# A change to a kernel

A Trainium2 kernel in raw Bass. Each change is traced through the code before it is run; then its result is given, and at the end why.

## The inputs

The reference program's inputs, by name, type and shape:

~~~text
L0_attn_x: float32 [4, 1024, 128]
L0_attn_time_decay: float32 [1, 1, 128]
L0_attn_time_first: float32 [1, 1, 128]
L0_attn_time_mix_k: float32 [1, 1, 128]
L0_attn_time_mix_v: float32 [1, 1, 128]
L0_attn_time_mix_r: float32 [1, 1, 128]
L0_attn_Wk: float32 [128, 128]
L0_attn_Wv: float32 [128, 128]
L0_attn_Wr: float32 [128, 128]
L0_attn_Wo: float32 [128, 128]
L0_ffn_w_gate: int32 [384, 128]
L0_ffn_w_up: int32 [384, 128]
L0_ffn_w_down: int32 [128, 384]
L1_attn_Wq: float32 [128, 128]
L1_attn_bq: float32 [128]
L1_attn_Wk: float32 [128, 128]
L1_attn_bk: float32 [128]
L1_attn_Wv: float32 [128, 128]
L1_attn_bv: float32 [128]
L1_attn_Wo: float32 [128, 128]
L1_attn_bo: float32 [128]
L1_ffn_ln_gamma: float32 [128]
L1_ffn_ln_beta: float32 [128]
L1_ffn_abel_w: float32 [128, 128]
L1_ffn_abel_b: float32 [128]
L1_ffn_moe_gate_w: float32 [128, 8]
L1_ffn_moe_gate_b: float32 [8]
L1_ffn_ew1: float32 [8, 128, 256]
L1_ffn_eb1: float32 [8, 256]
L1_ffn_ew2: float32 [8, 256, 128]
L1_ffn_eb2: float32 [8, 128]
L1_ffn_gens: float32 [3, 128, 128]
L1_ffn_gc_w: float32 [256, 1]
L1_ffn_gc_b: float32 [1]
~~~

## The kernel

This version passes the check below. Parts that the changes do not touch are left out, as marked.

~~~python
from contextlib import ExitStack
import concourse.bass as bass
from concourse import mybir
ALU = mybir.AluOpType
ACT = mybir.ActivationFunctionType
F32 = mybir.dt.float32
F16 = mybir.dt.float16
BF16 = mybir.dt.bfloat16
I32 = mybir.dt.int32
U32 = mybir.dt.uint32
AX = mybir.AxisListType
RMAX = bass.bass_isa.ReduceOp.max
P = 128
TILES = 4
# ... lines 15 to 17 left out
QSCALE = 1.0 / 127.0
WS = 64.0
# ... lines 20 to 27 left out
    before = [v for v in range(u) if MM1_BANK[v] == MM1_BANK[u]]
# ... lines 29 to 31 left out
def after(eng, sem, count):
    if isinstance(count, int) and count <= 0:
        return
    eng.wait_ge(sem, count)
# ... lines 36 to 40 left out
    def __init__(self, eng, sem, per_chunk=0):
        self.eng, self.sem, self.per_chunk = eng, sem, per_chunk
# ... lines 43 to 45 left out
    def link(self, instruction, wait=None):
# ... lines 47 to 87 left out
    def take(self, dims, dt=F32, parts=P):
        n = 1
        for d in dims:
            n *= d
        words = n if dt not in (F16, BF16) else n // 2
        view = self.whole[0:parts, self.used:self.used + words]
        self.used += words
        assert self.used <= self.whole.shape[1], self.used
        if dt != F32:
            view = view.bitcast(dt)
        if len(dims) == 2:
            view = view.rearrange("p (a b) -> p a b", a=dims[0])
        if len(dims) == 3:
            view = view.rearrange("p (a b c) -> p a b c", a=dims[0], b=dims[1])
        return view
def macaron_kernel(nc, ins, out):
    B, T, C = ins["L0_attn_x"].shape
    TOK = B * T
    NCH = TOK // CH
    NT = TOK // P
    HB = ins["L0_ffn_w_gate"].shape[0] // P
    E, _, EH = ins["L1_ffn_ew1"].shape
    EB = EH // P
    NU = E * EB
# ... lines 112 to 114 left out
    with ctx:
# ... lines 116 to 118 left out
        def sem(name):
            return ctx.enter_context(nc.semaphore(name))
        psum = ctx.enter_context(nc.psum_tensor("bank", [P, 8 * CH], F32))
        bank = [psum[:, i * CH:(i + 1) * CH] for i in range(8)]
        X = sb("X", [P, NT * P])
        ident = sb("ident", [P, P])
# ... lines 125 to 144 left out
        ew2hi = sb("ew2hi", [P, NU, P], F16)
        ew2lo = sb("ew2lo", [P, NU, P], F16)
        abhi = sb("abhi", [P, P], F16)
        ablo = sb("ablo", [P, P], F16)
        ebw = sb("ebw", [P, P])
# ... lines 150 to 190 left out
        f0.hlo = a.take([2 * HB, CH], F16)
# ... lines 192 to 215 left out
        sm = Buffers()
        sm.wi = a.take([3, HB * P], I32)
        sm.wf = a.take([3, HB * P])
        sm.wa = a.take([4, P])
        sm.ew1 = a.take([NU, P])
        sm.ew2 = a.take([NU, P])
        sm.ab = a.take([P])
        sm.eb2 = a.take([P], parts=E)
        sm.eb2T = a.take([E])
        sm.G = a.take([NROT, P])
        sm.GT = a.take([NROT, P])
        sm.rr = a.take([NROT, 2 * P])
        sm.ident3 = a.take([NROT, P])
        sm.MT = a.take([P])
        sm.R = a.take([P])
        sm.blkT = a.take([NU // TILES, CH])
        sm.bias = a.take([CH], parts=3)
        sm.bias_left = a.take([2, CH], parts=3)
        sm.bias_part = a.take([3, CH], BF16, parts=3)
        sm.bias_row = a.take([3, CH], parts=3)
        a = Arena(arena)
        mo = Buffers()
        mo.xn = a.take([CH])
        mo.xhi = a.take([2, CH], F16)
        mo.xlo = a.take([2, CH], F16)
        mo.wB = a.take([2, E, CH])
        mo.hw = a.take([4, CH])
        mo.hhi = a.take([8, CH], F16)
        mo.hlo = a.take([8, CH], F16)
        mo.ab = a.take([2, CH])
        mo.dm = a.take([CH])
        mo.r = a.take([CH])
        mo.lgs = a.take([TILES, E])
        mo.top = a.take([TILES, E])
        mo.topi = a.take([TILES, E], U32)
        mo.topf = a.take([TILES, E])
        mo.dtop = a.take([TILES])
        mo.th = a.take([TILES])
# ... lines 254 to 260 stand in the diff
        fl.qk = a.take([2, 2 * CH])
        fl.v = a.take([3, CH])
# ... lines 263 to 281 left out
        fl.oT = a.take([CH])
        fl.qqT = a.take([2, CH])
# ... lines 284 to 289 stand in the diff
        S0.w_ffn0 = sem("setup_w_ffn0")
        S0.w_attn0 = sem("setup_w_attn0")
        S0.w_moe = sem("setup_w_moe")
        S0.w_gens = sem("setup_w_gens")
        S0.w_flow = sem("setup_w_flow")
        S0.consts = sem("setup_consts")
        S0.pool = sem("setup_pool")
        S0.loop_pe = sem("setup_loop_pe")
        S0.pair = sem("setup_pair")
        S0.cast = sem("setup_cast")
        S0.trf = sem("setup_trf")
        S0.f0hi = sem("setup_f0hi")
        S0.decay = sem("setup_decay")
        S0.rest = sem("setup_rest")
        S0.e1hi = sem("setup_e1hi")
        S0.folds = sem("setup_folds")
        S0.small = sem("setup_small")
        S0.small2 = sem("setup_small2")
        S0.eb2T = sem("setup_eb2T")
        S0.g = sem("setup_g")
        S0.eye = sem("setup_eye")
        S0.w_ew2 = sem("setup_w_ew2")
        S0.var0 = sem("setup_var0")
        S0.f0lo = sem("setup_f0lo")
        S0.rots = sem("setup_rots")
        S0.gtp = sem("setup_gtp")
        S0.gt = sem("setup_gt")
        S0.rot = sem("setup_rot")
        S0.hp = sem("setup_hp")
        S0.mtp = sem("setup_mtp")
        S0.mt = sem("setup_mt")
        S0.ft = sem("setup_ft")
        S0.fT = sem("setup_fT")
        S0.fm = sem("setup_fm")
        S0.fhi = sem("setup_fhi")
        S0.flo = sem("setup_flo")
        S0.bias = S0.pool
        S0.bias_rows = sem("setup_bias_rows")
        S0.place = sem("setup_place")
# ... lines 329 to 335 left out
        FF = Semaphores()
        FF.z = sem("ffn_z")
        FF.tr = sem("ffn_tr")
        FF.x = sem("ffn_x")
        FF.xhi = sem("ffn_xhi")
        FF.xlo = sem("ffn_xlo")
        FF.gu = sem("ffn_gu")
        FF.sg = sem("ffn_sg")
        FF.h = sem("ffn_h")
        FF.hhi = sem("ffn_hhi")
        FF.hlo = sem("ffn_hlo")
        FF.down_mm = sem("ffn_down_mm")
        FF.y = sem("ffn_y")
        FF.down = sem("ffn_down")
        TM = Semaphores()
        TM.z = sem("mix_z")
        TM.tr = sem("mix_tr")
# ... lines 353 to 371 left out
        MO = Semaphores()
        MO.z = sem("moe_z")
        MO.tr = sem("moe_tr")
        MO.x = sem("moe_x")
        MO.own = sem("moe_own")
        MO.xhi = sem("moe_xhi")
        MO.xlo = sem("moe_xlo")
        MO.xn = sem("moe_xn")
        MO.logits = sem("moe_logits")
        MO.dtop = sem("moe_dtop")
        MO.th = sem("moe_th")
        MO.wpair = sem("moe_wpair")
        MO.wpT = sem("moe_wpT")
        MO.wT = sem("moe_wT")
        MO.abel_mm = sem("moe_abel_mm")
        MO.abel = sem("moe_abel")
# ... lines 388 to 393 stand in the diff
        MO.hlo = sem("moe_hlo")
        MO.mm2 = sem("moe_mm2")
        MO.dm = sem("moe_dm")
        MO.gate = sem("moe_gate")
        MO.tg = sem("moe_tg")
        MO.zadd = sem("moe_zadd")
        MO.m = sem("moe_m")
        MO.r = sem("moe_r")
        MO.rT = sem("moe_rT")
        FL = Semaphores()
        FL.z = sem("flow_z")
        FL.tr = sem("flow_tr")
# ... lines 406 to 448 left out
        FOLD = Buffers()
        FOLD.m, FOLD.turn, FOLD.small, FOLD.out, FOLD.row = 0, (1, 2, 3, 4), 7, (5, 6), 7
        CREDIT = 1
        def wait_apart(eng, sem, count, word=0):
# ... lines 453 to 460 left out
        def stages(eng, ffn0, mixing, experts, flow, ahead, products=False):
# ... lines 462 to 467 left out
            if products:
                eng.wait_ge(FF.down, NCH)
            else:
                eng.wait_ge(FF.x, NCH + CREDIT)
# ... lines 472 to 479 left out
            if products:
                eng.wait_ge(FF.down, 2 * NCH)
            else:
                eng.wait_ge(FF.x, 2 * NCH + CREDIT)
            eng.wait_ge(S0.flo, NU // TILES + 1)
            eng.wait_ge(S0.fhi, NU // TILES + 1)
# ... lines 486 to 502 left out
        wrows = nc.dram_tensor("wrows", [2, E, CH], F32).ap()
# ... lines 504 to 507 left out
        def _(sp):
            sp.dma_start(sm.G, ins["L1_ffn_gens"].rearrange("r p c -> p r c")).then_inc(S0.w_gens, 16)
# ... lines 510 to 512 left out
            sp.dma_start(sm.wi[:, 2, :], ins["L0_ffn_w_down"]).then_inc(S0.w_ffn0, 16)
            sp.dma_start(X3[:, 0:TILES, :], x_tiles[:, 0:TILES, :]).then_inc(S0.x_first, 16)
            for k, name in enumerate(("Wk", "Wv", "Wr", "Wo")):
                sp.dma_start(sm.wa[:, k, :], ins[f"L0_attn_{name}"]).then_inc(S0.w_attn0, 16)
# ... lines 517 to 523 left out
            for half in (slice(0, NU // 2), slice(NU // 2, NU)):
                sp.dma_start(sm.ew2[:, half, :], ew2_rows[:, half, :]).then_inc(S0.w_ew2, 16)
# ... lines 526 to 539 left out
            for dst, src in moe_loads:
                sp.dma_start(dst, src).then_inc(S0.w_moe, 16)
            for k, name in enumerate(("Wq", "Wk", "Wv", "Wo")):
                sp.dma_start(fw[:, k, :], ins[f"L1_attn_{name}"]).then_inc(S0.w_flow, 16)
            for k, name in enumerate(("bq", "bk", "bv", "bo")):
                for r in range(3):
                    sp.dma_start(sm.bias[r:r + 1, k * P:(k + 1) * P],
                                 ins[f"L1_attn_{name}"].rearrange("(o c) -> o c", o=1)).then_inc(S0.w_flow, 16)
            def routes(c):
# ... lines 549 to 560 stand in the diff
            for c in range(NCH):
                routes(c)
# ... lines 563 to 569 left out
            sp.wait_ge(stored, 16 * NCH)
        @block.gpsimd
        def _(pool):
            def setup():
                pool.memset(ident[:, :], 0.0).then_inc(S0.pool, 1)
                pool.memset(sm.ident3, 0.0).then_inc(S0.pool, 1)
                pool.wait_ge(S0.pool, 1)
                pool.affine_select(out=ident[:, :], in_=ident[:, :], compare_op=ALU.not_equal, fill=1.0, base=0,
# ... lines 578 to 584 left out
                pool.memset(ebw[:, :], 0.0).then_inc(S0.consts, 1)
# ... lines 586 to 632 left out
            def rstd_part(S, number, n):
                def link(instruction):
                    norm_chain.link(instruction)
                split = NCH - LATE[number]
                parts = ((0, 1), (1, 2), (2, split), (split, NCH)) if number != 5 else ((0, 1), (1, 2), (2, 4), (4, 8))
                part = lambda whole: chunk_cols(whole[:, :], slice(*parts[n]), number if number in STRIDED else 0)
                h = part(neghalf)
                if S is MO:
                    link(pool.tensor_tensor(part(rr), part(v2), h, ALU.pow))
                    link(pool.tensor_tensor(part(nbias2), part(nmean), part(rr), ALU.mult))
                else:
                    link(pool.tensor_tensor(part(veps), part(var), part(eps), ALU.add))
                    link(pool.tensor_tensor(part(rstd), part(veps), h, ALU.pow))
                    link(pool.tensor_tensor(part(nbias), part(nmean), part(rstd), ALU.mult))
                pool.memset(pool_spare[:, :], 0.0).then_inc(LN.rstd, 1)
            def keep_part(number, chunks):
# ... lines 649 to 652 left out
                link(pool.tensor_tensor(part(rstd), part(veps), part(neghalf), ALU.pow))
                link(pool.tensor_tensor(part(nbias), part(nmean), part(rstd), ALU.mult))
# ... lines 655 to 669 stand in the diff
                        pool.memset(fl.cum1, FLOW_EPS).then_inc(S.init, 1)
                        pool.memset(fl.cum2, FLOW_EPS).then_inc(S.init, 1)
                    rstd_part(S, number, n)
# ... lines 673 to 678 left out
                if number == 3:
                    pool.wait_ge(S0.small2, 1)
# ... lines 681 to 696 stand in the diff
                def step(i, p, far, lead, mid, lag):
                    o = p * CH
                    if mid:
# ... lines 700 to 710 left out
                            pool.wait_ge(S.sr, i + 1)
                            pool.tensor_tensor(tm.ns, tm.num, tm.sr[:, p, :], ALU.mult).then_inc(S.num, 1)
# ... lines 713 to 719 stand in the diff
                deep_pipeline(pool, first, NCH, step)
            def experts(S, first, number):
                def step(i, p, lead, mid, lag):
                    def low(u):
                        pool.wait_ge(S.hhi, NU * i + u + 1)
                        pool.tensor_tensor(mo.hlo[:, u % 8, :], mo.hw[:, u % 4, :], mo.hhi[:, u % 8, :],
                                           ALU.subtract).then_inc(S.hlo, 1)
                    for u in range(NU):
# ... lines 728 to 769 left out
        def _(act):
            A = act.activation
            def setup():
                act.wait_ge(S0.gtp, 1)
                A(sm.GT.rearrange("p a b -> p (a b)"), bank[6][:, 0:NROT * P], ACT.Copy).then_inc(S0.gt, 1)
                for k in range(3):
                    act.wait_ge(S0.trf, k + 1)
                    A(f0hi[:, k, :], bank[k][:, 0:HB * P], ACT.Copy).then_inc(S0.f0hi, 1)
# ... lines 778 to 785 left out
                normalise(0, 0, FF.z, 0, 1)
                for r in range(NROT):
                    act.wait_ge(S0.gtp, r + 2)
                    A(sm.rr[:, r, P:2 * P], bank[5 + r][:, P:2 * P], ACT.Copy).then_inc(S0.gt, 1)
                act.wait_ge(FF.tr, 1)
                A(f0.xhi[:, 0, :], bank[0][:, :], ACT.Copy).then_inc(FF.xhi, 1)
                act.wait_ge(S0.w_moe, 16 * N_MOE)
                act.wait_ge(S0.folds, 1)
                A(ew1hi[:, :, :], sm.ew1, ACT.Identity, scale=gamma_s[:, 0:1]).then_inc(S0.e1hi, 1)
                A(abhi[:, :], sm.ab, ACT.Identity, scale=gamma_s[:, 0:1]).then_inc(S0.e1hi, 1)
            def fold_a():
                act.wait_ge(S0.small, 1)
                A(sm.eb2T, bank[FOLD.m][:, 0:E], ACT.Copy).then_inc(S0.eb2T, 1)
                for g in range(NU // TILES):
                    act.wait_ge(S0.ft, g + 1)
                    A(sm.blkT[:, g, :], bank[FOLD.turn[g]][:, :], ACT.Copy).then_inc(S0.fT, 1)
                    if g == 0:
                        act.wait_ge(S0.mtp, 1)
                        A(sm.MT, bank[FOLD.m][:, 0:P], ACT.Copy).then_inc(S0.mt, 1)
                    if g == 1:
                        act.wait_ge(S0.mtp, 2)
                        A(sm.R, bank[FOLD.m][:, 0:P], ACT.Copy).then_inc(S0.mt, 1)
            def fold_b(blocks):
# ... lines 809 to 817 stand in the diff
                A(ebw[0:E, :], bank[FOLD.small][0:E, P:2 * P], ACT.Copy, scale=WS).then_inc(S0.fhi, 1)
            def normalise(c, zp, sem, first, number, tiles=range(TILES)):
                scale, bias = (rr, nbias2) if number in (4, 6) else (rstd, nbias)
                parts = (1, 2, 3, 4) if number == 5 else (1, 2, 4)
                if tiles[0] == 0 and isinstance(c, int) and c < first + len(parts):
                    act.wait_ge(LN.rstd, 4 * (number - 1) + parts[c - first])
                for t in tiles:
                    tile = tile_of(c - first, t, number)
                    last = A(Z[:, zp, t * P:(t + 1) * P], X[:, bass.ds(tile * P, P)], ACT.Identity,
                             bias=bias[:, bass.ds(tile, 1)], scale=scale[:, bass.ds(tile, 1)])
# ... lines 828 to 832 left out
            def ffn0(S, first, number):
                def step(i, p, lead, mid, lag):
                    def low(j):
                        act.wait_ge(S.h, HB * i + j + 1)
                        A(f0.hhi[:, HB * p + j, :], f0.h[:, (HB * p + j) % 2, :], ACT.Copy).then_inc(S.hhi, 1)
                    for j in range(HB):
                        if lead and mid and j == HB - 1:
                            act.wait_ge(S.tr, i + 2)
                            A(f0.xhi[:, 1 - p, :], bank[0][:, :], ACT.Copy).then_inc(S.xhi, 1)
                        if mid and not lead and j > 1:
                            low(j - 1)
                        if mid:
                            act.wait_ge(S.gu, HB * i + j + 1)
                            A(f0.sg[:, (HB * p + j) % 2, :], bank[1 + (HB * p + j) % 2][:, :], ACT.Silu,
                              scale=QSCALE).then_inc(S.sg, 1)
# ... lines 848 to 851 left out
                        if lag and j == 1:
                            act.wait_ge(S.down_mm, i)
                            A(f0.y, bank[5][:, :], ACT.Copy).then_inc(S.y, 1)
                        if lead and not mid and j == HB - 1:
# ... lines 856 to 862 stand in the diff
                        fold_b((2, 3))
# ... lines 864 to 866 left out
            def mixing(S, first, number):
                def step(i, p, far, lead, mid, lag):
                    n = 1 - p
                    def decays(m):
                        act.wait_ge(S.d, 2 * (i + 1) + m + 1)
                        for k, sign in enumerate((-1.0, 1.0) if m == 0 else (1.0, -1.0)):
                            A(tm.rl[:, 2 * m + k, :], tm.d[:, m, :], ACT.Relu, scale=sign).then_inc(S.rl, 1)
# ... lines 874 to 876 left out
                        A(tm.ex[:, 4 * n + 2 * m:4 * n + 2 * m + 2, :], tm.rl[:, 2 * m:2 * m + 2, :], ACT.Exp,
                          scale=-1.0).then_inc(S.ex, 1)
                    if far and lead:
                        normalise(i + 2, p, S.z, first, number)
                    if lead:
                        act.preload_act_table_set("natural_log_exp_and_others")
                        decays(0)
                    if far:
                        act.wait_ge(S.tr, i + 3)
                        after(act, S.kv, 3 * (i + 2))
                        o = 1 + p * CH
                        A(tm.XN[:, o:o + CH], bank[0][:, :], ACT.Copy).then_inc(S.xn, 1)
                    if lead:
# ... lines 890 to 895 stand in the diff
                        act.wait_ge(S.dex, 2 * i + 1)
                        A(tm.r0, tm.lnd, ACT.Exp, scale=-1.0).then_inc(S.dex, 1)
# ... lines 898 to 903 left out
            def experts(S, first, number):
                def step(i, p, lead, mid, lag, onward):
                    def high(c, u):
                        act.wait_ge(S.hw, NU * c + u + 1)
                        after(act, S.mm2, NU * c + u - 7)
                        A(mo.hhi[:, u % 8, :], mo.hw[:, u % 4, :], ACT.Copy).then_inc(S.hhi, 1)
                    def copies(i):
                        act.wait_ge(S.tr, i + 2)
                        A(mo.xn, bank[6][:, :], ACT.Copy).then_inc(S.xn, 1)
                        A(mo.xhi[:, 1 - p, :], bank[6][:, :], ACT.Copy).then_inc(S.xhi, 1)
                    for u in range(NU):
                        if mid:
                            act.wait_ge(S.mm1, NU * i + u + 1)
                            A(bank[MM1_BANK[u]][:, :], bank[MM1_BANK[u]][:, :], ACT.Gelu, scale=1.0 / WS,
# ... lines 918 to 926 left out
                        if lag and u == 9:
                            act.wait_ge(S.gate, i)
                            A(bank[6][:, :], bank[6][:, :], ACT.Tanh, scale=0.5, bias=gcbh[:, :]).then_inc(S.tg, 1)
                        if lead and u == 6:
                            act.wait_ge(S.dtop, i + 2)
                            A(mo.th, mo.dtop, ACT.Tanh, scale=0.5).then_inc(S.th, 1)
# ... lines 933 to 941 left out
            def flow(S, first, number):
                def turned_output(c):
                    act.wait_ge(S.oTp, c + 1)
                    after(act, S.out, c)
                    A(fl.oT, bank[4], ACT.Copy).then_inc(S.oT, 1)
# ... lines 947 to 953 left out
                def value_copy(a):
# ... lines 955 to 957 left out
                    A(fl.v[:, a % 3, :], bank[0], ACT.Copy).then_inc(S.v, 1)
                for i in range(-1, NCH + 1):
# ... lines 960 to 963 left out
                    if a < NCH:
                        act.wait_ge(S.tr, a + 1)
                        after(act, S.vp, a)
                        A(fl.xT, bank[1], ACT.Copy).then_inc(S.xT, 1)
                    if i == 0:
                        gates(a)
                    if now:
                        act.preload_act_table_set("natural_log_exp_and_others")
                        act.wait_ge(S.pr2, b + 1)
                        A(fl.cum2, psum[:, 3 * CH:5 * CH], ACT.Copy).then_inc(S.snap2, 1)
# ... lines 974 to 984 left out
                    if now:
                        act.wait_ge(S.rc, b + 1)
                        A(fl.cum3, bank[3][:, 0:TILES * HEADS], ACT.Copy).then_inc(S.snap3, 1)
                    if a + 1 < NCH:
                        normalise(a + 1, (a + 1) % 2, S.z, first, number)
                    if a < NCH:
                        act.wait_ge(S.pr, a + 1)
                        A(fl.cum1, psum[:, CH:3 * CH], ACT.Copy).then_inc(S.snap1, 1)
                    if now:
                        act.wait_ge(S.qqTp, b + 1)
                        after(act, S.oTp, b - 1)
                        A(fl.qqT[:, b % 2, :], bank[3], ACT.Copy).then_inc(S.qqT, 1)
# ... lines 997 to 1000 left out
        def _(dve):
            TS, TT, STT = dve.tensor_scalar, dve.tensor_tensor, dve.scalar_tensor_tensor
            flat = "p a b -> p (a b)"
            halves = "p (a b) -> p a b"
            def setup():
# ... lines 1006 to 1015 left out
                def low(k):
                    dve.wait_ge(S0.f0hi, k + 1)
                    TT(f0lo[:, k, :], bank[k][:, 0:HB * P], f0hi[:, k, :], ALU.subtract).then_inc(S0.f0lo, 1)
# ... lines 1019 to 1036 left out
                for i in range(SQUARINGS):
# ... lines 1038 to 1045 left out
                    if i == SQUARINGS - 3:
                        dve.wait_ge(S0.w_moe, 16 * N_MOE)
                        TS(gamma_s[:, :], gamma[:, :], WS, None, ALU.mult).then_inc(S0.folds, 1)
# ... lines 1049 to 1051 left out
                dve.wait_ge(FF.xhi, 1)
                TT(f0.xlo[:, 0, :], bank[0][:, :], f0.xhi[:, 0, :], ALU.subtract).then_inc(FF.xlo, 1)
                variances(1, False)
                variances(1, True)
# ... lines 1056 to 1062 left out
                STT(out=ew1lo[:, :, :], in0=sm.ew1, scalar=gamma_s[:, 0:1], in1=ew1hi[:, :, :], op0=ALU.mult,
                    op1=ALU.subtract)
                STT(out=ablo[:, :], in0=sm.ab, scalar=gamma_s[:, 0:1], in1=abhi[:, :], op0=ALU.mult,
                    op1=ALU.subtract)
# ... lines 1067 to 1069 left out
            def fold_a():
                small = bank[FOLD.row]
                dve.wait_ge(S0.small2, 1)
                dve.tensor_copy(gate_b4[:, :, :], small[:, 0:E].rearrange("p (o e) -> p o e", o=1)
                                .to_broadcast([P, TILES, E]))
# ... lines 1075 to 1080 stand in the diff
                    last = dve.bn_stats(stats[:, bass.ds(tile, 1), :], X[:, bass.ds(tile * P, P)])
                last.then_inc(LN.bn, 1)
            norm_chain = Chain(dve, LN.dve)
            def variances(number, last):
                split = NCH - LATE[number]
                chunks = slice(split, NCH) if last else slice(1 if number == 1 else 0, split)
                dve.wait_ge(LN.bn, NCH * number - 1 - (0 if last else LATE[number]))
                variance_of(chunks, number if number == 6 else 0, LN.var, number in (4, 6))
            def variance_of(chunks, number, sem, twice=False):
# ... lines 1090 to 1093 left out
                TT(m, col(1), col(4), ALU.subtract).then_inc(LN.dve, 1)
                TT(v, col(2), col(5), ALU.add).then_inc(LN.dve, 1)
                norm_chain.n += 2
                link(STT(out=nm, in0=col(1), scalar=-1.0, in1=col(4), op0=ALU.mult, op1=ALU.subtract))
                TS(nm, nm, 0.5, None, ALU.mult).then_inc(LN.dve, 1)
                norm_chain.n += 1
                link(STT(out=m, in0=m, scalar=0.25, in1=m, op0=ALU.mult, op1=ALU.mult))
                last = STT(out=v, in0=v, scalar=1.0 / P, in1=m, op0=ALU.mult, op1=ALU.add)
# ... lines 1102 to 1112 left out
            def add_to_x(c, first, in0, scalar, sem, number=0):
# ... lines 1114 to 1117 left out
                STT(out=xc, in0=in0, scalar=scalar, in1=xc, op0=ALU.mult, op1=ALU.add).then_inc(sem, 1)
# ... lines 1119 to 1128 left out
            def ffn0(S, first, number):
                if first == 0:
                    dve.memset(spare[:, 1:2], 0.0).then_inc(S.x, CREDIT)
                def step(i, p, lead, mid, lag):
                    if mid:
                        for j in range(HB):
                            if lead and j == HB - 1:
                                dve.wait_ge(S.xhi, i + 2)
                                TT(f0.xlo[:, 1 - p, :], bank[0][:, :], f0.xhi[:, 1 - p, :], ALU.subtract)\
# ... lines 1138 to 1140 left out
                            after(dve, S.hlo, HB * i + j - 1)
                            STT(out=f0.h[:, u, :], in0=bank[3 + u][:, :], scalar=QSCALE, in1=f0.sg[:, u, :],
                                op0=ALU.mult, op1=ALU.mult).then_inc(S.h, 1)
                            if not lead and j == 1:
                                variances(number + 1, False)
                    if lead and not mid:
                        dve.wait_ge(S.xhi, i + 2)
                        TT(f0.xlo[:, 1 - p, :], bank[0][:, :], f0.xhi[:, 1 - p, :], ALU.subtract)\
                            .then_inc(S.xlo, 1)
                    if lag:
                        dve.wait_ge(S.down, i)
                        add_to_x(i - 1, first, bank[7][:, :], 0.5 * QSCALE, S.x)
                        if mid and not lead:
                            u = HB * p + HB - 1
                            dve.wait_ge(S.hhi, HB * i + HB)
                            dve.wait_ge(S.hlo, HB * i + HB - 1)
                            TT(f0.hlo[:, u, :], f0.h[:, u % 2, :], f0.hhi[:, u, :], ALU.subtract).then_inc(S.hlo, 1)
                        if not mid and number == 1:
                            mixing_init()
# ... lines 1160 to 1166 stand in the diff
                dve.wait_ge(S.init, 1)
                dve.memset(spare[:, 1:2], 0.0).then_inc(S.x, CREDIT)
                def step(i, p, far, lead, mid, lag):
                    n, o = 1 - p, p * CH
                    if lead:
# ... lines 1172 to 1178 left out
                        STT(out=tm.d[:, 0, :], in0=tm.PM[:, before], scalar=w, in1=k, op0=ALU.add,
                            op1=ALU.subtract).then_inc(S.d, 1)
                        STT(out=tm.d[:, 1, :], in0=k, scalar=u, in1=tm.PM[:, before], op0=ALU.add,
                            op1=ALU.subtract).then_inc(S.d, 1)
                    if lag:
# ... lines 1184 to 1186 left out
                        if mid and not lead:
                            variances(number + 1, False)
# ... lines 1189 to 1226 left out
            def experts(S, first, number):
# ... lines 1228 to 1231 left out
                def step(i, p, lead, mid, lag):
# ... lines 1233 to 1235 left out
                    for u in range(NU):
                        if lag and u == 3:
                            dve.wait_ge(S.mm2, NU * i)
                            dve.wait_ge(S.abel, i)
                            STT(out=mo.dm, in0=bank[5][:, :], scalar=0.5 / WS, in1=mo.ab[:, n, :],
                                op0=ALU.mult, op1=ALU.subtract).then_inc(S.dm, 1)
                        if mid:
                            dve.wait_ge(S.gelu, NU * i + u + 1)
                            if u % (2 * EB) == 0:
                                dve.wait_ge(S.wB[u // (2 * EB)], 16 * i + 16)
                            after(dve, S.hlo, NU * i + u - 3)
                            TT(mo.hw[:, u % 4, :], bank[MM1_BANK[u]][:, :], mo.wB[:, p, u // EB, :], ALU.mult)\
                                .then_inc(S.hw, 1)
                        if lead and u == 3:
                            dve.wait_ge(S.xhi, i + 2)
                            TT(mo.xlo[:, n, :], bank[6][:, :], mo.xhi[:, n, :], ALU.subtract).then_inc(S.xlo, 1)
# ... lines 1252 to 1259 left out
                            if u == ZADD[-1]:
                                last.then_inc(S.zadd, 1)
# ... lines 1262 to 1268 stand in the diff
                                op1=ALU.mult).then_inc(S.m, 1)
                            dve.wait_ge(S.m, i)
                            STT(out=mo.r, in0=bank[6][:, :], scalar=0.5, in1=mo.ab[:, n, :], op0=ALU.mult,
                                op1=ALU.add).then_inc(S.r, 1)
                        if lead and u == 4:
# ... lines 1274 to 1280 left out
                            TT(mo.dtop.rearrange("p (t o) -> p t o", o=1), mo.top[:, :, 0:1], mo.top[:, :, 1:2],
                               ALU.subtract).then_inc(S.dtop, 1)
# ... lines 1283 to 1286 left out
                        if lead and u == 6:
# ... lines 1288 to 1291 left out
                            own.link(TT(mo.diff, mo.eq[:, 0, :, :], mo.eq[:, 1, :, :], ALU.subtract))
                        if lead and u == 7:
# ... lines 1294 to 1297 left out
                            TT(mo.wd, mo.wd, mo.sum, ALU.add).then_inc(S.wpair, 1)
# ... lines 1299 to 1306 left out
            def flow(S, first, number):
# ... lines 1308 to 1323 left out
                def row_dots(count, x, cum, out, sem_pr, sem):
                    STT(out=fl.pr, in0=x, scalar=FLOW_EPS, in1=cum, op0=ALU.add, op1=ALU.mult).then_inc(sem_pr, 1)
# ... lines 1326 to 1332 left out
                    tile_stats(c, number)
                dve.wait_ge(S0.place, 1)
# ... lines 1335 to 1342 stand in the diff
                    if 1 <= c < NCH - 1:
                        leave(c - 1)
# ... lines 1345 to 1350 stand in the diff
                        dve.wait_ge(S.ccp, b + 1)
                        dve.reciprocal(fl.rc, bank[3][:, 0:G]).then_inc(S.rc, 1)
                        dve.wait_ge(S.rc, b + 1)
                        after(dve, S.kc, b)
                        STT(out=fl.comp, in0=fl.cs, scalar=place[:, b:b + 1], in1=fl.rc, op0=ALU.mult, op1=ALU.mult)\
# ... lines 1356 to 1386 left out
        def _(pe):
            mm, tr = pe.matmul, pe.transpose
# ... lines 1389 to 1392 left out
            def setup():
# ... lines 1394 to 1399 left out
                for n in range(TAYLOR - 1):
                    for r in range(NROT):
                        pe.wait_ge(S0.rot, NROT * n + r + 1)
                        mm(bank[5 + r][:, 0:P], sm.GT[:, r, :], rot(r), start=True, stop=True).then_inc(S0.hp, 1)
# ... lines 1404 to 1413 left out
                for r in range(NROT):
                    pe.wait_ge(S0.rot, NROT * (TAYLOR - 1) + r + 1)
                    tr(bank[5 + r][:, P:2 * P], rot(r), ident[:, :]).then_inc(S0.gtp, 1)
                for i in range(SQUARINGS):
                    for r in range(NROT):
                        pe.wait_ge(S0.pair if i else S0.gt, NROT * (i - 1) + r + 1 if i else r + 2)
                        mm(bank[5 + r][:, 0:P], rotT(r), rot(r), start=True, stop=True)
                        mm(bank[5 + r][:, P:2 * P], rot(r), rotT(r), start=True, stop=True).then_inc(S0.loop_pe, 1)
# ... lines 1422 to 1427 left out
            def fold_a():
                pe.wait_ge(S0.w_moe, 16 * N_MOE)
                tr(bank[FOLD.m][:, 0:E], sm.eb2, ident[0:E, 0:E]).then_inc(S0.small, 1)
                pe.wait_ge(S0.w_ew2, 32)
                for g in range(NU // TILES):
                    for n in range(TILES):
                        last = tr(bank[FOLD.turn[g]][:, n * P:(n + 1) * P], sm.ew2[:, TILES * g + n, :], ident[:, :])
                    last.then_inc(S0.ft, 1)
                    if g == 0:
                        pe.wait_ge(S0.rots, NROT)
                        pe.wait_ge(S0.eb2T, 1)
                        mm(bank[FOLD.m][:, 0:P], rot(1), rotT(0), start=True, stop=True).then_inc(S0.mtp, 1)
                    if g == 1:
                        pe.wait_ge(S0.mt, 1)
                        mm(bank[FOLD.m][:, 0:P], sm.MT, rot(2), start=True, stop=True).then_inc(S0.mtp, 1)
            def fold_small():
                small = bank[FOLD.row]
                pe.wait_ge(S0.w_moe, 16 * N_MOE)
                pe.wait_ge(S0.folds, 2)
                mm(small[:, 0:E], ones[:, :], gate_b[:, :], start=True, stop=False, skip_group_check=True)
                mm(small[:, 0:E], beta_all[:, :], gate_w[:, :], start=False, stop=True, skip_group_check=True)
                mm(small[:, E:E + 1], ones[:, :], gcb[:, :], start=True, stop=True)
                for u in range(NU):
                    mm(small[:, 2 * E + u:2 * E + u + 1], sm.ew1[:, u, :], beta[:, 0:1], start=True, stop=True)
                mm(small[:, 2 * E + NU:2 * E + NU + 1], sm.ab, beta[:, 0:1], start=True, stop=True)\
                    .then_inc(S0.small2, 1)
            def fold_b(blocks):
# ... lines 1455 to 1461 stand in the diff
                    last.then_inc(S0.fm, 1)
                if blocks[0] == 0:
                    return
                pe.wait_ge(TM.x, NCH + CREDIT)
                mm(bank[FOLD.small][0:E, P:2 * P], sm.eb2T, sm.R, start=True, stop=True).then_inc(S0.fm, 1)
            def keep_busy(n, to):
                w = f0hi[:, :, :].rearrange("p a b -> p (a b)")
                for _ in range(n):
                    mm(bank[to][:, :], w[:, 0:P], w[:, P:P + CH], start=True, stop=True, skip_group_check=True)
            def turn_chunk(z, zp, sem_z, value, sem_out, to=0):
                pe.wait_ge(sem_z, value)
                for t in range(TILES):
                    last = tr(bank[to][:, t * P:(t + 1) * P], z[:, zp, t * P:(t + 1) * P], ident[:, :])
                last.then_inc(sem_out, 1)
            def ffn0(S, first, number):
                def step(i, p, lead, mid, lag):
                    for j in range(HB):
                        if mid:
# ... lines 1480 to 1486 left out
                                             f0.xlo[:, p, :])
# ... lines 1488 to 1494 stand in the diff
                                w = slice(m * P, (m + 1) * P)
                                last = three(bank[5][:, :], f0hi[:, 2, w], f0lo[:, 2, w], f0.hhi[:, u, :],
                                             f0.hlo[:, u, :], start=(m == 0), stop=(m == HB - 1))
# ... lines 1498 to 1500 left out
                        if lead and j == 1:
                            turn_chunk(Z, 1 - p, S.z, i + 2, S.tr)
                    if number == 3 and lead and not mid:
                        keep_busy(6, 4)
                    if number == 3 and mid and not lag:
                        fold_b((2, 3))
                    if lag:
                        pe.wait_ge(S.y, i)
                        after(pe, S.x, i - 1 + CREDIT)
                        for t in range(TILES):
                            tok = slice(t * P, (t + 1) * P)
                            last = tr(bank[7][:, tok], f0.y[:, tok], ident[:, :])
# ... lines 1513 to 1516 left out
            def mixing(S, first, number):
                def step(i, p, far, lead, mid, lag):
# ... lines 1519 to 1539 left out
                    if far:
# ... lines 1541 to 1544 left out
                        for m in (0, 2, 1):
# ... lines 1546 to 1552 left out
                            mm(to, wnow[:, m, :], tm.XN[:, o + 1:o + 1 + CH], start=True, stop=False)
                            mm(to, wlast[:, m, :], tm.XN[:, o:o + CH], start=False, stop=True).then_inc(S.kv, 1)
# ... lines 1555 to 1557 left out
            def experts(S, first, number):
                TAIL = {0: (10,), 1: (11, 12), 2: (13, 14), 3: (15,)}
                def step(i, p, lead, mid, lag):
                    n = 1 - p
                    def second(c, cp, u):
# ... lines 1563 to 1572 stand in the diff
                                pe.wait_ge(S.xlo, i + 1)
                            if u == 5 and not lag:
                                keep_busy(8, 5)
                            after(pe, S.hw, NU * i + bank_free(u))
                            three(bank[MM1_BANK[u]][:, :], ew1hi[:, u, :], ew1lo[:, u, :], mo.xhi[:, p, :],
                                  mo.xlo[:, p, :]).then_inc(S.mm1, 1)
                        for v in TAIL.get(u, ()) if lag else ():
# ... lines 1580 to 1582 left out
                        if lead and u == 1:
                            after(pe, S.x, i)
                            turn_chunk(Z, n, S.z, i + 2, S.tr, 6)
                        if lag and u == 8:
# ... lines 1587 to 1589 left out
                            mm(bank[6][:, :], gate_ab[:, :], mo.ab[:, n, :], start=True, stop=False,
                               skip_group_check=True)
                            pe.wait_ge(S.dm, i)
                            mm(bank[6][:, :], gate_dm[:, :], mo.dm, start=False, stop=True,
                               skip_group_check=True).then_inc(S.gate, 1)
                        if lead and u == 3:
                            pe.wait_ge(S.xn, i + 2)
                            if mid:
                                pe.wait_ge(S.wT, i + 1)
                            elif number == 4:
                                pe.wait_ge(FF.x, 2 * NCH + CREDIT)
                            after(pe, S.abel, i)
                            for t in range(TILES):
                                last = mm(bank[7][:, t * E:(t + 1) * E], mo.xn[:, t * P:(t + 1) * P], gate_g[:, :],
                                          start=True, stop=True)
                            last.then_inc(S.logits, 1)
                        if lag and u == 13:
# ... lines 1607 to 1609 left out
                            for t in range(TILES):
                                tok = slice(t * P, (t + 1) * P)
                                last = tr(bank[6][:, tok], mo.r[:, tok], ident[:, :])
                            last.then_inc(S.rT, 1)
                        if lead and u == 10:
# ... lines 1615 to 1623 stand in the diff
                            three(bank[7][:, :], abhi[:, :], ablo[:, :], mo.xhi[:, p, :], mo.xlo[:, p, :])\
                                .then_inc(S.abel_mm, 1)
                pipeline(pe, first, NCH, step)
            def flow(S, first, number):
# ... lines 1628 to 1631 left out
                def add(dst, w, x, start, stop):
                    return mm(dst, w, x, start=start, stop=stop, skip_group_check=True)
                def states(c, b):
                    pe.wait_ge(S.kv, TILES * c + b + 1)
                    for h in range(2):
                        after(pe, S.prod, 2 * (TILES * c + b) + h - 1)
                        mm(bank[5 + h], until[:, :], fl.kv[:, b, h * CH:(h + 1) * CH], start=True, stop=True)\
# ... lines 1639 to 1794 left out
~~~

## The check

Each version is built for the chip and then run in the instruction-level simulator with its race detector on. The run must end, and the outputs must be finite and agree with the reference within bounds. A version can fail by a data race, a semaphore race, a deadlock, NaN or inf, wrong values, a read of memory that it has not written, or a refusal by the build. The simulator fills memory that was never written with NaN and refuses most reads of bytes that still belong to an earlier tile.

## Change 1, to the kernel above

~~~diff
--- before.py
+++ after.py
@@ -254,7 +254,8 @@
         mo.eq = a.take([2, TILES, E])
         mo.sum = a.take([TILES, E])
         mo.diff = a.take([TILES, E])
-        mo.wd = a.take([TILES, E])
+        mo.wde = a.take([E, TILES])
+        mo.wd = mo.wde.rearrange("p e t -> p t e")
         a = Arena(arena)
         fl = Buffers()
         fl.xT = a.take([CH])
@@ -284,6 +285,7 @@
         fl.bdm = a.take([2, CH])
         a.used = max(a.used, TM_WORDS)
         mo.wT = a.take([2, CH])
+        mo.wrow = a.take([2, P], parts=E * TILES)
         S0 = Semaphores()
         S0.x_first = sem("setup_x_first")
         S0.x_rest = sem("setup_x_rest")
@@ -388,6 +390,7 @@
         MO.mm1 = sem("moe_mm1")
         MO.gelu = sem("moe_gelu")
         MO.wd = sem("moe_wd")
+        MO.wback = sem("moe_wback")
         MO.wB = [sem(f"moe_wB{k}") for k in range(E // 2)]
         MO.hw = sem("moe_hw")
         MO.hhi = sem("moe_hhi")
@@ -549,12 +552,16 @@
                 sp.wait_ge(MO.wT, c + 1)
                 for k in range(E // 2):
                     after(sp, MO.wB[k], 16 * c)
-                sp.dma_start(wrows[c % 2], mo.wT[0:E, c % 2, :]).then_inc(MO.wd, 16)
+                sp.dma_start(wrows[c % 2].rearrange("e (t k) -> (e t) k", k=P), mo.wrow[:, c % 2, :])\
+                    .then_inc(MO.wd, 16)
                 sp.wait_ge(MO.wd, 16 * (c + 1))
                 after(sp, MO.hw, NU * (c - 1))
                 for k in range(E // 2):
                     sp.dma_start(mo.wB[:, c % 2, 2 * k:2 * k + 2, :],
                                  wrows[c % 2, 2 * k:2 * k + 2, :].partition_broadcast(P)).then_inc(MO.wB[k], 16)
+                if c:
+                    sp.wait_ge(MO.mm2, NU * (c - 1) + NU // 4 + 1)
+                sp.dma_start(mo.wT[0:E, c % 2, :], wrows[c % 2]).then_inc(MO.wback, 16)
             def store(c):
                 sp.wait_ge(MO.x, c + (NCH + 1 + CREDIT))
                 sp.dma_start(out_parts[:, :, c:c + 1, :], X4[:, :, c:c + 1, :]).then_inc(stored, 16)
@@ -655,15 +662,8 @@
                 link(pool.tensor_scalar(part(keep), part(rstd), 0.5, 1.0, ALU.mult, ALU.add))
                 link(pool.tensor_scalar(part(shift), part(nbias), 0.5, None, ALU.mult))
                 pool.memset(pool_spare[:, :], 0.0).then_inc(LN.keep, 1)
-            def low_fold(blocks):
-                for g in blocks:
-                    pool.wait_ge(S0.fhi, g + 1)
-                    pool.tensor_tensor(ew2lo[:, TILES * g:TILES * g + TILES, :].rearrange("p a b -> p (a b)"),
-                                       sm.blkT[:, g, :],
-                                       ew2hi[:, TILES * g:TILES * g + TILES, :].rearrange("p a b -> p (a b)"),
-                                       ALU.subtract).then_inc(S0.flo, 1)
             def ahead(S, first, number):
-                for n in range({1: 1, 3: 2}.get(number, 0), 4):
+                for n in range({1: 1, 3: 1}.get(number, 0), 4):
                     pool.wait_ge(LN.var, 2 * number - (n < 3))
                     if number == 5 and n == 2:
                         pool.wait_ge(MO.rT, NCH)
@@ -681,16 +681,12 @@
                     pool.memset(mo.wT, 0.0)
             def ffn0(S, first, number):
                 def step(i, p, lead, mid, lag):
-                    if number == 3 and mid and not lead:
-                        low_fold((2, 3))
                     if mid:
                         for j in range(HB if lead else HB - 1):
                             u = HB * p + j
                             pool.wait_ge(S.hhi, HB * i + j + 1)
                             pool.tensor_tensor(f0.hlo[:, u, :], f0.h[:, u % 2, :], f0.hhi[:, u, :],
                                                ALU.subtract).then_inc(S.hlo, 1)
-                        if number == 3 and not lag:
-                            low_fold((0, 1))
                 pipeline(pool, first, NCH, step, led=number == 1)
             def mixing(S, first, number):
                 pool.wait_ge(S.init, 1)
@@ -713,7 +709,6 @@
                         else:
                             pool.wait_ge(LN.var, 2 * number + 1)
                             rstd_part(FF, number + 1, 0)
-                            rstd_part(FF, number + 1, 1)
                         pool.wait_ge(S.num, 3 * i + 2)
                         pool.wait_ge(S.dex, 2 * i + 2)
                         pool.tensor_tensor(tm.y0, tm.ns, tm.r0, ALU.mult).then_inc(S.num, 1)
@@ -809,9 +804,8 @@
                 for g in blocks:
                     act.wait_ge(S0.fm, g + 1)
                     A(ew2hi[:, TILES * g:TILES * g + TILES, :].rearrange("p a b -> p (a b)"),
-                      bank[FOLD.out[g % 2]][:, :], ACT.Copy, scale=WS)
-                    A(sm.blkT[:, g, :], bank[FOLD.out[g % 2]][:, :], ACT.Copy, scale=WS).then_inc(S0.fhi, 1)
-                if blocks[0] == 0:
+                      bank[FOLD.out[g % 2]][:, :], ACT.Copy, scale=WS).then_inc(S0.fhi, 1)
+                if blocks[-1] < NU // TILES - 1:
                     return
                 act.wait_ge(S0.fm, NU // TILES + 1)
                 act.wait_ge(S0.consts, N_CONST)
@@ -856,7 +850,7 @@
                             act.wait_ge(S.tr, i + 2)
                             A(f0.xhi[:, 1 - p, :], bank[0][:, :], ACT.Copy).then_inc(S.xhi, 1)
                     if number == 3 and lead and not mid:
-                        fold_b((0, 1))
+                        fold_b((1,))
                     if mid:
                         low(HB - 1)
                     if number == 3 and mid and not lag:
@@ -890,6 +884,8 @@
                         decays(1)
                     if mid and not lead:
                         fold_a()
+                        act.preload_act_table_set("natural_log_exp_and_others")
+                        fold_b((0,))
                     if mid:
                         act.wait_ge(S.den, i + 1)
                         A(tm.lnd, tm.den, ACT.Ln).then_inc(S.dex, 1)
@@ -1075,6 +1071,13 @@
                 TS(gcbh[:, :], small[:, E:E + 1], 0.5, None, ALU.mult)
                 TT(eb1[:, :], eb1[:, :], small[:, 2 * E:2 * E + NU], ALU.add)
                 TT(abel_b[:, :], abel_b[:, :], small[:, 2 * E + NU:2 * E + NU + 1], ALU.add).then_inc(S0.flo, 1)
+            def fold_low(blocks):
+                for g in blocks:
+                    dve.wait_ge(S0.fhi, g + 1)
+                    STT(out=ew2lo[:, TILES * g:TILES * g + TILES, :].rearrange("p a b -> p (a b)"),
+                        in0=bank[FOLD.out[g % 2]][:, :], scalar=WS,
+                        in1=ew2hi[:, TILES * g:TILES * g + TILES, :].rearrange("p a b -> p (a b)"),
+                        op0=ALU.mult, op1=ALU.subtract).then_inc(S0.flo, 1)
             def tile_stats(c, number=0):
                 for t in range(TILES):
                     tile = tile_of(c, t, number)
@@ -1160,7 +1163,10 @@
                         wait_apart(dve, S.x, i + CREDIT)
                         tile_stats(i - 1 - first)
                     if lead and not mid and number == 3:
+                        fold_low((0, 1))
                         last_norm(number)
+                    if mid and not lag and number == 3:
+                        fold_low((2, 3))
                 pipeline(dve, first, NCH, step, led=number == 1)
             def mixing(S, first, number):
                 w, u = wneg[:, 0:1], tvec[:, 1:2]
@@ -1262,7 +1268,7 @@
                         if lead and u == 10:
                             dve.wait_ge(S.wpT, i + 2)
                             after(dve, S.wd, 16 * i)
-                            dve.tensor_copy(mo.wT[0:E, n, :], bank[7][0:E, :]).then_inc(S.wT, 1)
+                            dve.tensor_copy(mo.wrow[:, n, :], bank[7][0:E * TILES, 0:P]).then_inc(S.wT, 1)
                         if lag and u == 10:
                             dve.wait_ge(S.tg, i)
                             STT(out=bank[6][:, :], in0=bank[6][:, :], scalar=1.0, in1=mo.dm, op0=ALU.add,
@@ -1335,8 +1341,6 @@
                 for i in range(-1, NCH + 1):
                     a, b, c = i + 1, i, i - 1
                     now = 0 <= b < NCH
-                    if b == NCH:
-                        variances(number + 1, False)
                     if 0 <= c:
                         turn(c, 0)
                         turn(c, 1)
@@ -1345,6 +1349,8 @@
                     if now:
                         dve.wait_ge(S.c2, b + 1)
                         row_dots(b + 1, fl.qk[:, b % 2, :], psum[:, 3 * CH:5 * CH], fl.con, S.pr2, S.con)
+                    if b == NCH - 1:
+                        variances(number + 1, False)
                     if 0 <= c and b != NCH - 1:
                         turn(c, 2)
                     if now:
@@ -1455,7 +1461,8 @@
                 pe.wait_ge(S0.mt, 2)
                 for g in blocks:
                     pe.wait_ge(S0.fT, g + 1)
-                    after(pe, S0.fhi, g - 1)
+                    if g > 1:
+                        pe.wait_ge(S0.flo, g)
                     for n in range(TILES):
                         last = mm(bank[FOLD.out[g % 2]][:, n * P:(n + 1) * P], sm.blkT[:, g, n * P:(n + 1) * P],
                                   sm.R, start=True, stop=True)
@@ -1488,7 +1495,7 @@
                             last.then_inc(S.gu, 1)
                         if lag and j == 1:
                             if number == 3:
-                                pe.wait_ge(S0.fhi, 3)
+                                pe.wait_ge(S0.flo, 4)
                             for m in range(HB):
                                 pe.wait_ge(S.hlo, HB * i + m + 1 - HB)
                                 u = HB * (1 - p) + m
@@ -1563,10 +1570,12 @@
                         pe.wait_ge(S.hlo, NU * c + u + 1)
                         if u == 0:
                             after(pe, S.dm, c)
-                            mm(bank[5][:, :], ebw[:, :], mo.wT[:, cp, :], start=True, stop=False,
+                        if u == NU // 4:
+                            pe.wait_ge(S.wback, 16 * c + 16)
+                            mm(bank[5][:, :], ebw[:, :], mo.wT[:, cp, :], start=False, stop=False,
                                skip_group_check=True)
                         three(bank[5][:, :], ew2hi[:, u, :], ew2lo[:, u, :], mo.hhi[:, u % 8, :],
-                              mo.hlo[:, u % 8, :], start=False, stop=(u == NU - 1)).then_inc(S.mm2, 1)
+                              mo.hlo[:, u % 8, :], start=(u == 0), stop=(u == NU - 1)).then_inc(S.mm2, 1)
                     for u in range(NU):
                         if mid:
                             if u == 0:
@@ -1615,9 +1624,8 @@
                             if not mid:
                                 keep_busy(9, 2)
                             pe.wait_ge(S.wpair, i + 2)
-                            for t in range(TILES):
-                                last = tr(bank[7][0:E, t * P:(t + 1) * P], mo.wd[:, t, :], ident[:, :])
-                            last.then_inc(S.wpT, 1)
+                            tr(bank[7][0:E * TILES, 0:P], mo.wde.rearrange("p e t -> p (e t)"), ident[:, :])\
+                                .then_inc(S.wpT, 1)
                         if mid and u == 12:
                             if lead:
                                 pe.wait_ge(S.wT, i + 2)
~~~

### Trace

1. Hunks in order.
- `mo.wd` becomes a `p t e` view of a new e-major `mo.wde`, same size.
- New arena buffer `mo.wrow` [2, P] on E*TILES partitions, after `mo.wT`.
- New semaphore `MO.wback`.
- `routes`: `wrows` is filled from `mo.wrow`, and a new DMA brings `wrows` back into `mo.wT[0:E]`.
- Pool: `low_fold` is gone; `ahead` for number 3 starts at part 1; mixing computes part 0 only.
- ACT: for each block `fold_b` writes only `ew2hi`; it is called as `(0,)` in mixing, then `(1,)` and `(2, 3)`.
- DVE: `fold_low` makes `ew2lo` from banks 5 and 6; the route copy goes to `mo.wrow`; `variances` in flow moves earlier.
- PE: `fold_b` waits `S0.flo`; `down` waits `flo` 4; the `ebw` product moves to u == NU // 4; one transpose replaces four.

2. Layout. NU is 16, from the TAIL table ending at 15. Column e*TILES+t of `mo.wde` is weight (e, t). `tr(bank[7][0:E * TILES, 0:P], ...)` puts it on partition e*TILES+t with token k along the row. The destination `"e (t k) -> (e t) k"` writes that partition to `wrows[e, t*P + k]`, which is the layout the old `mo.wT` row held. `mo.wd` as [P, TILES, E] keeps its indices and steps only in the free dimension. The indices agree. The arena grows by 256 words, 1 KiB per partition; the arena's size is left out.

3. Is `mo.wrow` overwritten too soon? At step i DVE writes slot (i+1)%2 for chunk i+1, after `after(dve, S.wd, 16 * i)`, the completion of chunk i-1's store from that slot. Step -1 and step 0 need no wait; step 1 waits 16, chunk 0's store. Closed by that wait.

4. Can the returning DMA hit `mo.wT` while PE reads it? For chunk c, `sp.wait_ge(MO.mm2, NU * (c - 1) + NU // 4 + 1)`: c=1 waits 5, c=2 waits 21. Count 5 is chunk 0's `three` at u=4, behind the `ebw` product on PE, and the Trainium skill's TensorE page says matmuls complete in program order. The slot of chunk c-2 is therefore free. PE reads its slot only after `pe.wait_ge(S.wback, 16 * c + 16)`.

5. Could two DMAs meet one `wback` wait? DMA c+1 is issued only after mm2 reaches NU*c+5, hence after PE passed its wait for 16c+16. Only one is in flight, so the skill's warning about sharing a DMA semaphore does not bite.

6. Is `wrows[c % 2]` rewritten under the return read? The next write is in `routes(c+2)`. SP has by then passed the mm2 wait in `routes(c+1)`, which lies after PE saw `wback` 16c+16. The read has landed. The return read itself follows `sp.wait_ge(MO.wd, 16 * (c + 1))`.

7. Does this close a cycle? PE at second(c, 4) needs wback(c). SP issues that after mm2 of chunk c-1 reaches its fifth product, which needs wB and wback of c-1, both issued in `routes(c-1)`. The chain only goes back in chunks. The wB broadcasts of c are issued before the new wait, so Gelu products of c are not held.

8. Rows E..127 of `mo.wT` are read too. `pool.memset(mo.wT, 0.0)` stays and the DMA touches rows 0:E only. The DMA follows DVE's `S.wT`, so it inherits whatever ordering the old DVE write had; the exact waits behind the memset are left out.

9. Bank 5 accumulation. First is `three(... start=(u == 0) ...)` at u=0, after `after(pe, S.dm, c)`; at u=4 `ebw` joins with start=False, stop=False; u=15 stops. The clear at u=0 is over the bank, later products add to written columns. Could `keep_busy(8, 5)` clear the sum? It stands at u=5 of the step with no lag. The placement of seconds 0..9 is left out, and TAIL carries 10..15 into the next step, which fits seconds starting at u=6; the old first product would have been harmed equally by an earlier start. The diff does not alter that order.

10. `flo` counts. DVE `fold_a` gives one, `fold_low` four: total 5, matching `NU // TILES + 1`. If `fold_a` comes first (its call is left out), PE's g=2 waits 2 (block 0 read from bank 5), g=3 waits 3 (block 1 read from bank 6), and `down` waits 4 (block 2 read from bank 5). `fhi` gives 4 plus 1 for `ebw`, again 5. All increments of `flo` now come from one engine.

11. Banks. `fold_low` waits `fhi` g+1, so ACT has finished reading the bank before DVE does. ACT reads block 1 in bank 6 while DVE may read block 0 in bank 5: different banks. The STT has one PSUM input and an SBUF fp16 output, legal on VectorE.

12. Fold cycle in ffn number 3. Step -1: ACT `fold_b((1,))` gives fhi 2; DVE then does flo 2, 3. Step 0: PE fm 3 and 4 need flo 2 and 3; ACT gives fhi 3, 4; DVE at the end of step 0 gives flo 4, 5; PE's `down` in step 1 needs 4. No loop. `last_norm` now stands behind fhi 2, and fhi 2 needs rstd parts 0 and 1 at most, which need var 5 only.

13. ACT `fold_b((0,))` in the last mixing step waits fm 1 before the Ln. Could PE reach its (0, 1) call only after something that Ln feeds? That call is left out; its needs, `mt` 2 and `fT`, come from ACT's `fold_a` just before. The printed lines show no cycle, though this is the least visible point.

14. Rstd part 1 moves from mixing to `ahead`, starting at n=1, waiting var 5, the same value mixing waits. `LN.rstd` increments keep their order 9, 10, 11, 12. ACT's chunk 1 waits 10, after mixing on Pool.

15. Flow `variances(6, False)` moves to i = NCH-1. By then `leave(c - 1)` has run for c = 1..NCH-2, and none is printed between there and the old place at i = NCH. The bn wait is met if no hidden leave lies between; lines 1356 to 1386 are left out.

16. Weighing: no printed fault was found. The riskiest new access is the DMA into `mo.wT`, closed by the mm2 wait and the `wback` wait. The remaining risk is deadlock through steps 13 or 15. The forecast is that the version passes.

Verdict before the run: it passes the check (chance of passing: 77 in 100).

### Result

The version passed the check.

## Why change 1 passed

A near version failed with a semaphore race:

~~~text
SemaphoreRace: SP (I-121) increments semaphore 198:moe_wback from 16 to 32 and is not ordered after PE (I-8422)'s wait for it >= 16, which can be met by SP (I-109) (incremented it to 16) and also by this update: on hardware the wait may pass after either.
~~~

From that version to this one:

~~~diff
--- before.py
+++ after.py
@@ -560,4 +560,6 @@
                     sp.dma_start(mo.wB[:, c % 2, 2 * k:2 * k + 2, :],
                                  wrows[c % 2, 2 * k:2 * k + 2, :].partition_broadcast(P)).then_inc(MO.wB[k], 16)
+                if c:
+                    sp.wait_ge(MO.mm2, NU * (c - 1) + NU // 4 + 1)
                 sp.dma_start(mo.wT[0:E, c % 2, :], wrows[c % 2]).then_inc(MO.wback, 16)
             def store(c):
@@ -1569,5 +1571,5 @@
                         if u == 0:
                             after(pe, S.dm, c)
-                        if u == NU // 2:
+                        if u == NU // 4:
                             pe.wait_ge(S.wback, 16 * c + 16)
                             mm(bank[5][:, :], ebw[:, :], mo.wT[:, cp, :], start=False, stop=False,
~~~

The rule comes from the message: an increment that a wait did not count, but that could also satisfy it, must be ordered after that wait or after the increments that the wait counted.

The weak point is `MO.wback`, one semaphore for every chunk's DMA into `mo.wT`. PE waits `16 * c + 16`. In the near version nothing printed in `routes(1)` waits for PE's chunk 0 wait, or for the increment which that wait counts: `MO.wT`, `MO.wd` and `MO.wB` concern the transposed weights, their store and their broadcasts, and `after(sp, MO.hw, NU * (c - 1))` is a wait for 0, which returns at once. So the increment from 16 to 32 could meet PE's wait for 16, as the message says.

The passing version adds `sp.wait_ge(MO.mm2, NU * (c - 1) + NU // 4 + 1)`. For c = 1 this is 5, the increment on the `three` at u = 4. PE issues it after its wait at `u == NU // 4`, so the next DMA cannot start before that wait has passed. Moving PE's wait from u = 8 to u = 4 matters too: with the wait left at u = 8, a count of 5 would be reached before it and prove nothing (not run). The same count shows that the earlier `ebw` product has finished reading its slot.

The Trainium skill's DMA page gives the chip's side: with two DMAs in flight on one semaphore, the later one's engine increments can fill the count before the earlier data lands.

The trace in hindsight. The forecast was right. Steps 4 and 5 decided it: 5 and 21 are the correct counts for c = 1 and c = 2, and each lies behind PE's wait for `wback`. Step 8 left the order behind the `mo.wT` memset to unprinted waits. Step 9 inferred the placement of the early `second` calls, step 10 assumed that DVE's `fold_a` comes first, and steps 13 and 15 rested on left-out calls. The pass settles in the simulator the deadlock doubts of 13 and 15 and the memset order of step 8; it does not confirm the guessed placements themselves.

To carry over. When a change adds a DMA per iteration on one shared semaphore, and the consumer waits for each one's count and not only for the total, check that issuing the next DMA waits for the previous one's completion or for something the consumer produces after its own wait for the previous one, and in the second case recount that threshold against where the consumer's wait stands.
